# A change to a kernel

A Trainium2 kernel in raw Bass. Each change is traced through the code before it is run; then its result is given, and at the end why.

## The inputs

From the reference program:

~~~python
kernel_name = 'mk_dlrm_tower_d1_rec_r8_a25f33'
~~~

The reference program's inputs, by name, type and shape:

~~~text
dense_ctx: float32 [512, 16]
ids: int32 [512, 32]
tbl_0: float32 [125000, 64]
tbl_1: float32 [125000, 64]
tbl_2: float32 [125000, 64]
tbl_3: float32 [1250, 64]
tbl_4: float32 [1000, 64]
tbl_5: float32 [12500, 64]
tbl_6: float32 [12500, 64]
tbl_7: float32 [12500, 64]
tbl_8: float32 [1250, 64]
tbl_9: float32 [1250, 64]
tbl_10: float32 [1000, 64]
tbl_11: float32 [1250, 64]
tbl_12: float32 [1250, 64]
tbl_13: float32 [1000, 64]
tbl_14: float32 [1250, 64]
tbl_15: float32 [1250, 64]
tbl_16: float32 [1000, 64]
tbl_17: float32 [1250, 64]
tbl_18: float32 [1250, 64]
tbl_19: float32 [1000, 64]
tbl_20: float32 [1250, 64]
tbl_21: float32 [1250, 64]
tbl_22: float32 [1250, 64]
tbl_23: float32 [1250, 64]
tbl_24: float32 [1250, 64]
tbl_25: float32 [12500, 64]
tbl_26: float32 [1250, 64]
tbl_27: float32 [12500, 64]
tbl_28: float32 [12500, 64]
tbl_29: float32 [1250, 64]
tbl_30: float32 [12500, 64]
tbl_31: float32 [1250, 64]
W_top1: float32 [272, 512]
b_top1: float32 [512]
W_top2: float32 [512, 256]
b_top2: float32 [256]
W_top3: float32 [256, 1]
L0_rec_W0: float32 [128, 1024]
L0_rec_b0: float32 [128]
L0_rec_W1: float32 [128, 4096]
L0_rec_b1: float32 [128]
~~~

## The kernel

This version passes the check below.

~~~python
import concourse.bass as bass
from concourse import mybir
from contextlib import ExitStack
import numpy as np
B = 512
M = 32
D = 64
O = 128
HALF = M // 2
SHIFTS = 4
LAST = 4
PAIRS = SHIFTS * HALF + LAST
GRAM = HALF // 2
COLS = PAIRS + GRAM + 1
VCOLS = PAIRS + 1
UNIT = 32
SUB = UNIT // 2
GROUP = 8
UNITS = B // UNIT
SLOTS = 8
ROW_SLOTS = 4
AHEAD = 4
PER_GATHER = 128 // M
TILES = UNIT // PER_GATHER
TOP1, TOP2 = 512, 256
DENSE = 16
BANK = 512
W1_PARTS = (0, 2, 8, 16, 24, 32)
def build(nc, table, ids, base, w1t, w0p, w0x, w0g, cin_b, top1, top1d, top2, top3, b_top, dense, out):
    F32, I32 = mybir.dt.float32, mybir.dt.int32
    ALU, ACT = mybir.AluOpType, mybir.ActivationFunctionType
    with ExitStack() as ctx:
        def sb(name, cols, dt=F32):
            return ctx.enter_context(nc.sbuf_tensor(name, [128, cols], dt))
        def sem(name):
            return ctx.enter_context(nc.semaphore(name))
        def at(t, col, dims, part=0, parts=128):
            row = t[:, :].ap[0][0]
            return bass.AP(t[:, :].tensor, part * row + col, [[row, parts]] + dims)
        t_sb = sb("t_sb", SLOTS * COLS * UNIT)
        coef = sb("coef", VCOLS * O)
        coef_t_at = SLOTS // 2 * COLS * UNIT
        rows = sb("rows", ROW_SLOTS * TILES * D)
        prod = [sb(f"prod{n}", SUB // 2 * 4 * COLS) for n in range(4)]
        xx = [sb(f"xx{n}", SUB * 2 * M) for n in range(2)]
        w1_sb = sb("w1_sb", M * O)
        w0p_sb = sb("w0p_sb", 4 * VCOLS)
        w0x_sb = sb("w0x_sb", 2 * 2 * HALF * HALF)
        w0g_sb = w0x_sb
        ident = sb("ident", 128)
        fold4 = sb("fold4", 3 * UNIT)
        acc_sb = [sb(f"acc_sb{n}", 2 * O) for n in range(2)]
        cin_bias = sb("cin_bias", 4)
        top_bias = sb("top_bias", 6)
        top3_sb = sb("top3_sb", 2)
        idx = sb("idx", UNITS * TILES, I32)
        cross = coef
        pair_in, cross_in, base_in = 0, 2 * 4 * VCOLS, 2 * 4 * VCOLS + 4 * HALF * HALF
        ids_in = base_in + idx.shape[1]
        top1_at, top1d_at = 0, 2 * TOP1
        top2_at = top1d_at + 128
        dense_at = top2_at + 4 * TOP2
        z_at = dense_at + B
        hid1, hid2 = prod[0:2], prod[2]
        psum = ctx.enter_context(nc.psum_tensor("psum", [128, 8 * BANK], F32))
        def bank(n, col=0, cols=BANK, part=0, parts=128):
            return psum[part:part + parts, n * BANK + col:n * BANK + col + cols]
        XT = 0
        SPARE = 1
        TG = 2
        ACC = 6
        Z = SPARE
        L1 = XT
        L3 = TG + 2
        C_BANKS = (ACC, ACC + 1, SPARE, TG)
        W_BANKS = (ACC, ACC + 1, SPARE)
        ids_in_sb = sem("ids_in_sb")
        w0p_in_sb, w0x_in_sb = sem("w0p_in_sb"), sem("w0x_in_sb")
        w1_in_sb = [sem(f"w1_in_sb{n}") for n in range(len(W1_PARTS) - 1)]
        small_in_sb = sem("small_in_sb")
        top_in_sb = sem("top_in_sb")
        w0g_in_sb = sem("w0g_in_sb")
        idx_ready = sem("idx_ready")
        ident_zero, ident_ready = sem("ident_zero"), sem("ident_ready")
        gathered = [sem(f"gathered{s}") for s in range(ROW_SLOTS)]
        xt_done = sem("xt_done")
        xx_ready = sem("xx_ready")
        gram_ready = sem("gram_ready")
        prod_ready = sem("prod_ready")
        fills_ready = sem("fills_ready")
        w0_ready = sem("w0_ready")
        bias_ready = sem("bias_ready")
        t_done = sem("t_done")
        t_copied = [sem(f"t_copied{p}") for p in range(2)]
        cin_done = sem("cin_done")
        acc_copied = sem("acc_copied")
        z_done, z_copied = sem("z_done"), sem("z_copied")
        fold4_step, fold4_ready = sem("fold4_step"), sem("fold4_ready")
        u_done = sem("u_done")
        u_pairs = sem("u_pairs")
        u_cross = sem("u_cross")
        fold_step = sem("fold_step")
        coef_tr = sem("coef_tr")
        coef_ready = [sem(f"coef_ready{n}") for n in range(2)]
        l1_done, l1_ready = sem("l1_done"), sem("l1_ready")
        l2_done, l2_ready = sem("l2_done"), sem("l2_ready")
        l3_done, l3_ready = sem("l3_done"), sem("l3_ready")
        stored = sem("stored")
        W_PARTS = [(16, 17, 19, 21), (21, 22, 24, 26), (26, 28, 30, 32)]
        TOP_DMAS = 3 + 2 * TOP1 // 128
        W_ROWS = 10
        V_GROUPS = -(-VCOLS // 4)
        COPIER = [n % 3 // 2 for n in range(V_GROUPS)]
        def wait(eng, s, n):
            if n > 0:
                eng.wait_ge(s, n)
        block = ctx.enter_context(nc.Block())
        @block.sync
        def _(sp):
            sp.dma_start(at(t_sb, ids_in, [[1, idx.shape[1]]]).bitcast(I32), ids).then_inc(ids_in_sb, 16)
            sp.dma_start(at(t_sb, pair_in, [[1, 2 * 4 * VCOLS]]), w0p).then_inc(w0p_in_sb, 16)
            for n, (x0, x1) in enumerate(zip(W1_PARTS, W1_PARTS[1:])):
                sp.dma_start(w1_sb[:, x0 * O:x1 * O], w1t[:, x0 * O:x1 * O]).then_inc(w1_in_sb[n], 16)
            sp.dma_start(cin_bias[:, 0:2], cin_b).then_inc(small_in_sb, 16)
            sp.dma_start(top_bias[:, :], b_top).then_inc(small_in_sb, 16)
            sp.wait_ge(u_done, 2 * M)
            sp.dma_start(w0g_sb[:, :], w0g).then_inc(w0g_in_sb, 16)
            sp.dma_start(w1_sb[:, top1_at:top1_at + 2 * TOP1], top1).then_inc(top_in_sb, 16)
            sp.dma_start(w1_sb[:, top2_at:top2_at + 4 * TOP2], top2).then_inc(top_in_sb, 16)
            sp.dma_start(top3_sb[:, :], top3).then_inc(top_in_sb, 16)
            for j in range(TOP1 // 128):
                sp.dma_start(w1_sb[32 * j:32 * j + DENSE, top1d_at:top1d_at + 128], top1d[:, 128 * j:128 * (j + 1)])\
                    .then_inc(top_in_sb, 16)
                sp.dma_start(w1_sb[32 * j:32 * j + DENSE, dense_at:dense_at + B], dense).then_inc(top_in_sb, 16)
            sp.wait_ge(l3_ready, 2)
            row = prod[3][:, :].ap[0][0]
            sp.dma_start(out, bass.AP(prod[3][:, :].tensor, 0, [[32 * row, 4], [1, B // 4]])).then_inc(stored, 16)
            sp.wait_ge(stored, 16)
        def copier(group, p):
            return int(p == 1 and group % 2 == 1 and group // 4 != AHEAD - 1)
        def copied(n, groups):
            return sum(copier(i, p) == n for i in range(groups) for p in range(2))
        def transpose_rows(pe, u):
            s = u % ROW_SLOTS
            pe.wait_ge(gathered[s], (u // ROW_SLOTS + 1) * 16 * TILES)
            wait(pe, xx_ready, 2 * u)
            wait(pe, gram_ready, 2 * u)
            for t in range(TILES // 2):
                c = (s * TILES + 2 * t) * D
                last = pe.matmul(bank(XT, 128 * t, 128), rows[:, c:c + 2 * D], ident[:, :],
                                 is_transpose=True, start=True, stop=True)
            last.then_inc(xt_done, 1)
        def t_group(pe, u, v):
            g = v // 2
            if v % 2 == 0:
                pe.wait_ge(gram_ready, 2 * u + g + 1)
                pe.wait_ge(prod_ready, 2 * u + g + 1)
            for n in range(2):
                wait(pe, t_copied[n], copied(n, 4 * u + v - 1))
            for n in range(2):
                for p in range(2):
                    j = 4 * (v % 2) + 2 * p + n
                    x, y = (SUB // 2 * g + j) * 2 * M + HALF, 4 * j * COLS
                    for k in range(2):
                        for r in range(2):
                            last = pe.matmul(bank(TG + 2 * (v % 2) + r, 2 * n * COLS, 2 * COLS, 32 * (2 * p + k), M),
                                             xx[u % 2][D * r:D * (r + 1), x:x + M],
                                             prod[2 * (u % 2) + g][D * r:D * (r + 1),
                                                                   y + 2 * k * COLS:y + 2 * (k + 1) * COLS],
                                             start=True, stop=True)
            last.then_inc(t_done, 1)
        def t_at(u):
            return u % SLOTS * COLS * UNIT
        def copy_t(eng, copy, n, u, v):
            for p in range(2):
                if copier(4 * u + v, p) != n:
                    continue
                if SLOTS // 2 <= u < SLOTS:
                    eng.wait_ge(coef_tr, V_GROUPS)
                wait(eng, cin_done, u - SLOTS + 1)
                eng.wait_ge(t_done, 4 * u + v + 1)
                for e in range(2):
                    src = at(psum, (TG + 2 * (v % 2)) * BANK + e * COLS, [[1, COLS], [BANK, 2], [2 * COLS, 2]], D * p, D)
                    dst = at(t_sb, t_at(u) + v * GROUP + 4 * p, [[UNIT, COLS], [2, 2], [1, 2]], D * e, D)
                    last = copy(dst, src)
                last.then_inc(t_copied[n], 1)
        def act_copy_t(act, u, v):
            copy_t(act, lambda o, i: act.activation(o, i, ACT.Copy), 0, u, v)
        def dve_copy_t(dve, u, v):
            copy_t(dve, dve.tensor_copy, 1, u, v)
        def act_xx(act, u, g):
            act.wait_ge(xt_done, u + 1)
            wait(act, t_done, 4 * (u - 1))
            src = at(psum, XT * BANK + g * SUB // 2 * M, [[HALF, SUB], [0, 2], [1, HALF]])
            dst = at(xx[u % 2], g * SUB // 2 * 2 * M, [[M, SUB], [HALF, 2], [1, HALF]])
            act.activation(dst, src, ACT.Copy).then_inc(xx_ready, 1)
        def act_gram(act, u, g):
            act.wait_ge(xt_done, u + 1)
            wait(act, t_done, 4 * (u - 2) + 2 * (g + 1))
            src = at(psum, XT * BANK + g * SUB // 2 * M, [[HALF, SUB], [GRAM, 2], [1, GRAM]])
            dst = at(prod[2 * (u % 2) + g], PAIRS, [[2 * COLS, SUB], [COLS, 2], [1, GRAM]])
            act.activation(dst, src, ACT.Copy).then_inc(gram_ready, 1)
        def products(dve, u, g, part=None):
            p, x, x0 = prod[2 * (u % 2) + g], xx[u % 2], g * SUB // 2 * 2 * M
            if part in (None, 0):
                dve.wait_ge(xx_ready, 2 * u + g + 1)
                wait(dve, t_done, 4 * (u - 2) + 2 * (g + 1))
            for e in range(2):
                if part in (None, e):
                    last = dve.tensor_tensor(at(p, e * COLS, [[2 * COLS, SUB], [HALF, SHIFTS], [1, HALF]]),
                                             at(x, x0, [[M, SUB], [0, SHIFTS], [1, HALF]]),
                                             at(x, x0 + SHIFTS * e, [[M, SUB], [1, SHIFTS], [1, HALF]]), ALU.mult)
            if part in (None, 2):
                last = dve.tensor_tensor(at(p, SHIFTS * HALF, [[2 * COLS, SUB], [COLS, 2], [1, LAST]]),
                                         at(x, x0, [[M, SUB], [LAST, 2], [1, LAST]]),
                                         at(x, x0 + HALF // 2, [[M, SUB], [LAST, 2], [1, LAST]]), ALU.mult)
                last.then_inc(prod_ready, 1)
            return last
        def weight_products(pe, x):
            if x in W1_PARTS:
                pe.wait_ge(w1_in_sb[W1_PARTS.index(x)], 16)
            k, y = divmod(x, HALF)
            w = w1_sb[:, x * O:(x + 1) * O]
            if x == 0:
                pe.wait_ge(w0_ready, 1)
            wait(pe, u_cross, x - 1)
            pe.matmul(bank(W_BANKS[2 * x % 3], 0, 4 * VCOLS), w, w0p_sb[:, :], start=True, stop=True)\
                .then_inc(u_done, 1)
            c = (2 * k * HALF + y) * HALF
            if x == 0:
                pe.wait_ge(w0_ready, 2)
            wait(pe, u_pairs, x)
            pe.matmul(bank(W_BANKS[(2 * x + 1) % 3], 0, HALF * HALF), w, w0x_sb[:, c:c + HALF * HALF],
                      start=True, stop=True).then_inc(u_done, 1)
        def copy_pairs(act, x):
            act.wait_ge(u_done, 2 * x + 1)
            src = at(psum, W_BANKS[2 * x % 3] * BANK, [[VCOLS, 4], [1, VCOLS]])
            act.activation(at(t_sb, coef_t_at + x, [[M, 4], [128, VCOLS]]), src, ACT.Copy).then_inc(u_pairs, 1)
        def copy_cross(dve, x):
            dve.wait_ge(u_done, 2 * x + 2)
            dve.tensor_copy(cross[:, x * HALF * HALF:(x + 1) * HALF * HALF],
                            bank(W_BANKS[(2 * x + 1) % 3], 0, HALF * HALF)).then_inc(u_cross, 1)
        XS, KS = HALF * HALF, HALF ** 3
        def add_cross(eng, e, i, k, dims, src, src_dims):
            dst = coef_t_at + i * 128 + 2 * M * e + HALF + HALF * k
            return eng.tensor_tensor(at(t_sb, dst, dims), at(t_sb, dst, dims), at(cross, src, src_dims), ALU.add)
        def fold_first(eng, shifts, step):
            for e in range(2):
                mine = [s for s in shifts if s // SHIFTS == e]
                for k in range(2 if mine else 0):
                    last = add_cross(eng, e, mine[0] % SHIFTS * HALF, k,
                                     [[HALF * 128, len(mine)], [128, HALF], [1, HALF]],
                                     k * KS + mine[0] * HALF, [[HALF, len(mine)], [XS, HALF], [1, HALF]])
            for e in range(2 if 0 in shifts else 0):
                last = add_cross(eng, e, SHIFTS * HALF, 0, [[HALF, 2], [128, LAST], [1, HALF]],
                                 LAST * e * XS + HALF // 2 * HALF, [[KS, 2], [XS, LAST], [1, HALF]])
            last.then_inc(step, 1)
        def fold_second(eng, shifts, step):
            for s in shifts:
                e, i = divmod(s, SHIFTS)
                for h, n in ((0, HALF - s), (HALF - s, s)) if s else ():
                    last = add_cross(eng, e, i * HALF + h, 0, [[HALF, 2], [128, n], [1, HALF]],
                                     (h + s) % HALF * XS + (HALF - s) * HALF, [[KS, 2], [XS, n], [1, HALF]])
            for e in range(2 if 0 in shifts else 0):
                last = add_cross(eng, e, SHIFTS * HALF, 0, [[HALF, 2], [128, LAST], [1, HALF]],
                                 (HALF // 2 + LAST * e) * XS + HALF // 2 * HALF, [[KS, 2], [XS, LAST], [1, HALF]])
            last.then_inc(step, 1)
        def transpose_coef(pe, n):
            if n < HALF and n % 4 == 0:
                pe.wait_ge(fold_step, 2 + n // 4)
            if n >= 4:
                pe.wait_ge(coef_ready[COPIER[n - 4]], COPIER[:n - 3].count(COPIER[n - 4]))
            for i in range(4 * n, min(4 * n + 4, VCOLS)):
                c = coef_t_at + i * 128
                last = pe.matmul(bank(C_BANKS[n % 4], (i - 4 * n) * 128, 128), t_sb[:, c:c + 128],
                                 ident[:, :], is_transpose=True, start=True, stop=True)
            last.then_inc(coef_tr, 1)
        def copy_coef(eng, copy, n):
            if n == COPIER.index(COPIER[n]):
                eng.wait_ge(fold_step, 1 + SHIFTS)
            c = min(4, VCOLS - 4 * n) * O
            eng.wait_ge(coef_tr, n + 1)
            copy(coef[:, 4 * n * O:4 * n * O + c], bank(C_BANKS[n % 4], 0, c)).then_inc(coef_ready[COPIER[n]], 1)
        STEPS = UNITS - AHEAD
        PARTS = 4 * (UNITS - 1) // STEPS
        def acc(u):
            return (ACC + u % 2) * BANK
        def cin_part(pe, u, part):
            if part == 0:
                for n in range(2):
                    pe.wait_ge(t_copied[n], copied(n, 4 * (u + 1)))
                wait(pe, acc_copied, u - 1)
                for n in range(2):
                    pe.wait_ge(coef_ready[n], COPIER.count(n))
                for i in range(GRAM):
                    cin_tile(pe, u, i % 4, 0, PAIRS + i, w0g_sb[:, i * O:(i + 1) * O], i < 4, i >= GRAM - 4)
            for i in range(VCOLS * part // 4, VCOLS * (part + 1) // 4):
                last = cin_tile(pe, u, i % 4, 1, i if i < PAIRS else COLS - 1, coef[:, i * O:(i + 1) * O],
                                i < 4, i >= VCOLS - 4)
            if part == 3:
                last.then_inc(cin_done, 1)
        def cin_tile(pe, u, j, n, col, w, start, stop):
            c = t_at(u) + col * UNIT
            return pe.matmul(at(psum, acc(u) + n * O, [[1, O]], UNIT * j, UNIT), t_sb[:, c:c + UNIT], w,
                             start=start, stop=stop, tile_position=(0, UNIT * j))
        def copy_acc(eng, copy, u):
            eng.wait_ge(cin_done, u + 1)
            wait(eng, z_done, u - 1)
            copy(acc_sb[u % 2][:, :], at(psum, acc(u), [[1, 2 * O]])).then_inc(acc_copied, 1)
        def fold_z(pe, u):
            pe.wait_ge(acc_copied, u + 1)
            if u == 0:
                pe.wait_ge(fold4_ready, 1)
            wait(pe, z_copied, u)
            for n in range(2):
                last = pe.matmul(bank(Z, n * UNIT, UNIT), acc_sb[u % 2][:, n * O:(n + 1) * O],
                                 fold4[:, 0:UNIT], start=True, stop=True)
            last.then_inc(z_done, 1)
        def copy_z(act, u):
            act.wait_ge(z_done, u + 1)
            for n in range(2):
                last = act.activation(at(w1_sb, z_at + n * B + u * UNIT, [[1, UNIT]]),
                                      bank(Z, n * UNIT, UNIT),
                                      ACT.Identity, bias=cin_bias[:, 2 + n:3 + n])
            last.then_inc(z_copied, 1)
        def ended(u, g):
            n = PARTS * (u - AHEAD)
            return [x for x in range(UNITS - 1) if (n <= 4 * x + 3 < n + 2 if g else n - PARTS + 2 <= 4 * x + 3 < n)]
        def late(u):
            return u >= UNITS - 4
        @block.gpsimd
        def _(pool):
            pool.memset(ident[:, :], 0.0).then_inc(ident_zero, 1)
            pool.wait_ge(ident_zero, 1)
            pool.affine_select(out=ident[:, :], in_=ident[:, :], compare_op=ALU.not_equal, fill=1.0, base=0,
                               pattern=[[-1, 128]], channel_multiplier=1).then_inc(ident_ready, 1)
            pool.wait_ge(idx_ready, 1)
            for u in range(UNITS):
                s = u % ROW_SLOTS
                if u >= ROW_SLOTS:
                    pool.wait_ge(xt_done, u - ROW_SLOTS + 1)
                for n in range(TILES):
                    c = (s * TILES + n) * D
                    g = u * TILES + n
                    pool.indirect_dma_start(rows[:, c:c + D], None, table[:, :],
                                            bass.IndirectOffsetOnAxis(ap=idx[:, g:g + 1], axis=0))\
                        .then_inc(gathered[s], 16)
        @block.tensor
        def _(pe):
            pe.wait_ge(ident_ready, 1)
            for n in range(10):
                pe.matmul(bank(TG, 0, 128), ident[:, :], ident[:, :], start=True, stop=True)
            def weights(start, end):
                for x in range(start, end):
                    weight_products(pe, x)
            def l1_dense(pe, j):
                pe.matmul(bank(L1 + j), w1_sb[32 * j:32 * j + DENSE, top1d_at:top1d_at + 128],
                          w1_sb[32 * j:32 * j + DENSE, dense_at:dense_at + B], start=True, stop=False)
            weights(0, W_ROWS)
            transpose_rows(pe, 0)
            weights(W_ROWS, W_PARTS[0][0])
            transpose_rows(pe, 1)
            pe.wait_ge(fills_ready, 1)
            for u, (x0, x1, x2, x3) in enumerate(W_PARTS):
                t_group(pe, u, 0)
                t_group(pe, u, 1)
                weights(x0, x1)
                t_group(pe, u, 2)
                weights(x1, x2)
                t_group(pe, u, 3)
                weights(x2, x3)
                transpose_rows(pe, u + 2)
            for v in range(4):
                t_group(pe, AHEAD - 1, v)
            pe.wait_ge(u_pairs, M)
            pe.wait_ge(u_cross, M)
            for n in range(V_GROUPS):
                if n == C_BANKS.index(TG):
                    for p in range(2):
                        pe.wait_ge(t_copied[p], copied(p, AHEAD * 4 - 1))
                transpose_coef(pe, n)
                if n == V_GROUPS - 4:
                    transpose_rows(pe, AHEAD + 1)
            n = max(n for n in range(V_GROUPS) if C_BANKS[n % 4] == TG)
            pe.wait_ge(coef_ready[COPIER[n]], COPIER[:n + 1].count(COPIER[n]))
            pe.wait_ge(w0g_in_sb, 16)
            def parts(start, end):
                for n in range(start, end):
                    cin_part(pe, n // 4, n % 4)
                    if n % 4 == 3 and n > 4:
                        fold_z(pe, n // 4 - 1)
            for u in range(AHEAD, UNITS):
                p = PARTS * (u - AHEAD)
                t_group(pe, u, 0)
                t_group(pe, u, 1)
                parts(p, p + 2)
                t_group(pe, u, 2)
                t_group(pe, u, 3)
                if u + 2 < UNITS and not late(u + 2):
                    transpose_rows(pe, u + 2)
                if u + 1 < UNITS and late(u + 1):
                    transpose_rows(pe, u + 1)
                parts(p + 2, p + PARTS)
            last_u = UNITS - 1
            pe.wait_ge(top_in_sb, TOP_DMAS * 16)
            pe.wait_ge(xx_ready, 2 * UNITS)
            pe.wait_ge(gram_ready, 2 * UNITS)
            for n in range(2):
                pe.wait_ge(t_copied[n], copied(n, UNITS * 4 - 1))
            cin_part(pe, last_u, 0)
            cin_part(pe, last_u, 1)
            fold_z(pe, last_u - 1)
            cin_part(pe, last_u, 2)
            cin_part(pe, last_u, 3)
            for j in range(TOP1 // 128):
                if j != Z - L1:
                    l1_dense(pe, j)
            fold_z(pe, last_u)
            pe.wait_ge(z_copied, UNITS)
            l1_dense(pe, Z - L1)
            for n in range(2):
                for j in range(TOP1 // 128):
                    c = top1_at + n * TOP1 + 128 * j
                    last = pe.matmul(bank(L1 + j), w1_sb[:, c:c + 128], w1_sb[:, z_at + n * B:z_at + (n + 1) * B],
                                     start=False, stop=(n == 1))
                    if n == 1:
                        last.then_inc(l1_done, 1)
            for j in range(TOP2 // 128):
                for n in range(TOP1 // 128):
                    if j == 0:
                        pe.wait_ge(l1_ready, n + 1)
                    c = top2_at + n * TOP2 + 128 * j
                    last = pe.matmul(bank(ACC + j), w1_sb[:, c:c + 128],
                                     hid1[n // 2][:, n % 2 * B:(n % 2 + 1) * B], start=(n == 0), stop=(n == 3))
                last.then_inc(l2_done, 1)
            for n in range(TOP2 // 128):
                pe.wait_ge(l2_ready, n + 1)
                for j in range(4):
                    c = n * B + j * B // 4
                    last = pe.matmul(bank(L3, 0, B // 4, 32 * j, 1), top3_sb[:, n:n + 1],
                                     hid2[:, c:c + B // 4], start=(n == 0), stop=(n == 1), tile_position=(0, 32 * j))
            last.then_inc(l3_done, 1)
        @block.scalar
        def _(act):
            def pairs(start, end):
                for x in range(start, end):
                    copy_pairs(act, x)
            act.dma_start(at(t_sb, base_in, [[1, idx.shape[1]]]).bitcast(I32), base).then_inc(ids_in_sb, 16)
            act.dma_start(at(t_sb, cross_in, [[1, 4 * HALF * HALF]]), w0x).then_inc(w0x_in_sb, 16)
            def rows_pieces(u):
                return [(f, u, g) for f in (act_xx, act_gram) for g in range(2)]
            def piece(pieces, n):
                for f, u, g in pieces[:n]:
                    f(act, u, g)
                del pieces[:n]
            pairs(0, W_ROWS)
            pieces = rows_pieces(0)
            piece(pieces, 2)
            for x in range(W_ROWS, W_PARTS[0][0]):
                pairs(x, x + 1)
                piece(pieces, 1)
            for u, (x0, x1, x2, x3) in enumerate(W_PARTS):
                pieces = rows_pieces(u + 1)
                piece(pieces, 2)
                act_copy_t(act, u, 0)
                piece(pieces, 1)
                act_copy_t(act, u, 1)
                for x in range(x0, x3):
                    if x == x1:
                        act_copy_t(act, u, 2)
                    if x == x2:
                        act_copy_t(act, u, 3)
                    pairs(x, x + 1)
                    piece(pieces, 1)
            for v in range(4):
                act_copy_t(act, AHEAD - 1, v)
                if v == 1:
                    act_xx(act, AHEAD, 0)
            pieces = rows_pieces(AHEAD)[1:]
            for n in range(V_GROUPS):
                if COPIER[n] == 0:
                    copy_coef(act, lambda o, i: act.activation(o, i, ACT.Copy), n)
                    piece(pieces, 1)
            for g in range(2):
                act_xx(act, AHEAD + 1, g)
            act.wait_ge(bias_ready, 1)
            act.wait_ge(u_done, 2 * M)
            for u in range(AHEAD, UNITS):
                for g in range(2):
                    act_copy_t(act, u, 2 * g)
                    act_copy_t(act, u, 2 * g + 1)
                    if u + 1 < UNITS and not late(u + 1):
                        act_gram(act, u + 1, g)
                    for x in ended(u, g):
                        if x > 0:
                            copy_z(act, x - 1)
                if u + 2 < UNITS and not late(u + 2):
                    act_xx(act, u + 2, 0)
                    act_xx(act, u + 2, 1)
                if u + 1 < UNITS and late(u + 1):
                    for g in range(2):
                        act_xx(act, u + 1, g)
                        act_gram(act, u + 1, g)
            for x in range(UNITS - 3, UNITS):
                copy_z(act, x)
            for j in range(TOP1 // 128):
                act.wait_ge(l1_done, j + 1)
                act.activation(hid1[j // 2][:, j % 2 * B:(j % 2 + 1) * B], bank(L1 + j), ACT.Relu,
                               bias=top_bias[:, j:j + 1]).then_inc(l1_ready, 1)
            for j in range(TOP2 // 128):
                act.wait_ge(l2_done, j + 1)
                act.activation(hid2[:, j * B:(j + 1) * B], bank(ACC + j), ACT.Relu,
                               bias=top_bias[:, 4 + j:5 + j]).then_inc(l2_ready, 1)
            act.wait_ge(l3_done, 1)
            for j in range(2):
                last = act.activation(at(prod[3], 0, [[1, B // 4]], 32 * j, 1), bank(L3, 0, B // 4, 32 * j, 1), ACT.Copy)
            last.then_inc(l3_ready, 1)
        @block.vector
        def _(dve):
            dve.wait_ge(ids_in_sb, 32)
            n = idx.shape[1]
            dve.tensor_tensor(idx[:, :], at(t_sb, ids_in, [[1, n]]).bitcast(I32),
                              at(t_sb, base_in, [[1, n]]).bitcast(I32), ALU.add).then_inc(idx_ready, 1)
            dve.wait_ge(w0p_in_sb, 16)
            n = 4 * VCOLS
            dve.tensor_tensor(w0p_sb[:, :], t_sb[:, pair_in:pair_in + n], t_sb[:, pair_in + n:pair_in + 2 * n],
                              ALU.add).then_inc(w0_ready, 1)
            dve.wait_ge(w0x_in_sb, 16)
            n = HALF * HALF
            dve.tensor_tensor(at(w0x_sb, 0, [[2 * n, 2], [n, 2], [1, n]]), at(t_sb, cross_in, [[n, 2], [0, 2], [1, n]]),
                              at(t_sb, cross_in + 2 * n, [[n, 2], [0, 2], [1, n]]), ALU.add).then_inc(w0_ready, 1)
            def cross_copies(start, end):
                for x in range(start, end):
                    copy_cross(dve, x)
            for n in range(8):
                cross_copies(n, n + 1)
                last = dve.memset(at(prod[n // 2], COLS * (1 + SUB * (n % 2)) - 1, [[COLS, SUB]]), 1.0)
            last.then_inc(fills_ready, 1)
            dve.wait_ge(fills_ready, 1)
            cross_copies(8, W_ROWS)
            for n in range(6):
                products(dve, 0, n // 3, n % 3)
                cross_copies(W_ROWS + n, W_ROWS + n + 1)
            for u, (x0, x1, x2, x3) in enumerate(W_PARTS):
                products(dve, u + 1, 0, 0)
                dve_copy_t(dve, u, 1)
                cross_copies(x0, x1)
                products(dve, u + 1, 0, 1)
                cross_copies(x1, x2)
                products(dve, u + 1, 0, 2)
                products(dve, u + 1, 1, 0)
                dve_copy_t(dve, u, 3)
                cross_copies(x2, x2 + 1)
                products(dve, u + 1, 1, 1)
                cross_copies(x2 + 1, x3)
                products(dve, u + 1, 1, 2)
            dve.wait_ge(u_pairs, M)
            dve.wait_ge(u_cross, M)
            fold_first(dve, range(2 * SHIFTS), fold_step)
            dve.wait_ge(fold_step, 1)
            for i in range(SHIFTS):
                fold_second(dve, (i, SHIFTS + i), fold_step)
            copies = [n for n in range(V_GROUPS) if COPIER[n] == 1]
            for n in range(6):
                products(dve, AHEAD, n // 3, n % 3)
                for m in copies[n:n + 1]:
                    copy_coef(dve, dve.tensor_copy, m)
            dve.wait_ge(ident_ready, 1)
            dve.tensor_tensor(at(fold4, UNIT, [[UNIT, 2], [1, UNIT]]), at(ident, 0, [[UNIT, 2], [1, UNIT]]),
                              at(ident, 2 * UNIT, [[UNIT, 2], [1, UNIT]]), ALU.add).then_inc(fold4_step, 1)
            dve.wait_ge(fold4_step, 1)
            dve.tensor_tensor(fold4[:, 0:UNIT], fold4[:, UNIT:2 * UNIT], fold4[:, 2 * UNIT:3 * UNIT], ALU.add)\
                .then_inc(fold4_ready, 1)
            dve.wait_ge(small_in_sb, 32)
            dve.tensor_scalar(cin_bias[:, 2:4], cin_bias[:, 0:2], float(D), None, ALU.mult).then_inc(bias_ready, 1)
            for u in range(AHEAD, UNITS):
                for g in range(2):
                    dve_copy_t(dve, u, 2 * g + 1)
                    if u + 1 < UNITS and not late(u + 1):
                        products(dve, u + 1, g)
                    for x in ended(u, g):
                        copy_acc(dve, dve.tensor_copy, x)
                if u + 1 < UNITS and late(u + 1):
                    for g in range(2):
                        products(dve, u + 1, g)
            copy_acc(dve, dve.tensor_copy, UNITS - 2)
            copy_acc(dve, dve.tensor_copy, UNITS - 1)
            dve.wait_ge(l3_done, 1)
            for j in range(2, 4):
                last = dve.tensor_copy(at(prod[3], 0, [[1, B // 4]], 32 * j, 1), bank(L3, 0, B // 4, 32 * j, 1))
            last.then_inc(l3_ready, 1)
def _pairs():
    out = np.zeros((2, 2, PAIRS, 2), np.int64)
    for e in range(2):
        for k in range(2):
            at = [(h, (h + s) % HALF) for s in range(SHIFTS * e, SHIFTS * (e + 1)) for h in range(HALF)]
            at += [(h, h + HALF // 2) for h in range(LAST * e, LAST * (e + 1))]
            out[e, k] = np.array(at) + HALF * k
    return out.reshape(4, PAIRS, 2)
def kernel(**inputs):
    import concourse.bacc as bacc
    from concourse import mybir as _mybir
    from concourse.bass_utils import run_bass_kernel_spmd
    a = {name: np.asarray(x) for name, x in inputs.items()}
    tables = [a[f"tbl_{f}"] for f in range(M)]
    starts = np.cumsum([0] + [t.shape[0] for t in tables])[:-1].astype(np.int32)
    ids = a["ids"].reshape(UNITS, TILES // 2, 2, 2, 2, M).transpose(2, 4, 5, 0, 1, 3).reshape(128, -1)
    base = np.ascontiguousarray(np.broadcast_to(np.tile(starts, PER_GATHER)[:, None], ids.shape))
    w0 = a["L0_rec_W0"].reshape(O, M, M)
    w1 = a["L0_rec_W1"].reshape(O, M, O)
    pairs = _pairs()
    w0p = np.zeros((O, 2, 4, VCOLS), w0.dtype)
    w0p[:, 0, :, :PAIRS] = w0[:, pairs[..., 0], pairs[..., 1]]
    other = pairs[..., 0] != pairs[..., 1]
    w0p[:, 1, :, :PAIRS][:, other] = w0[:, pairs[..., 1], pairs[..., 0]][:, other]
    w0p[:, 0, 0, PAIRS] = a["L0_rec_b0"]
    lo, hi = slice(0, HALF), slice(HALF, M)
    w0x = np.stack([w0[:, lo, hi], w0[:, hi, lo], w0[:, hi, lo].transpose(0, 2, 1), w0[:, lo, hi].transpose(0, 2, 1)], axis=1)
    w0g = w0.reshape(O, M, 2, 2, GRAM).transpose(3, 2, 1, 4, 0).reshape(128, GRAM * O)
    arrays = {
        "table": np.concatenate(tables, axis=0),
        "ids": ids,
        "base": base,
        "w1t": w1.transpose(2, 1, 0).reshape(O, M * O),
        "w0p": w0p.reshape(O, -1),
        "w0x": w0x.reshape(O, -1),
        "w0g": w0g,
        "cin_b": np.stack([a["L0_rec_b0"], a["L0_rec_b1"]], axis=1),
        "top1": a["W_top1"][:2 * O].reshape(2, O, TOP1).transpose(1, 0, 2).reshape(O, -1),
        "top1d": a["W_top1"][2 * O:],
        "top2": a["W_top2"].reshape(4, 128, TOP2).transpose(1, 0, 2).reshape(128, -1),
        "top3": a["W_top3"].reshape(2, 128).T,
        "b_top": np.concatenate([a["b_top1"].reshape(4, 128), a["b_top2"].reshape(2, 128)], axis=0).T,
        "dense": a["dense_ctx"].T,
    }
    arrays = {name: np.ascontiguousarray(x) for name, x in arrays.items()}
    nc = bacc.Bacc("TRN2", target_bir_lowering=False, num_devices=1)
    args = [nc.dram_tensor(name, x.shape, _mybir.dt.from_np(x.dtype), kind="ExternalInput").ap()
            for name, x in arrays.items()]
    out = nc.dram_tensor("out", (4, B // 4), _mybir.dt.float32, kind="ExternalOutput").ap()
    build(nc, *args, out)
    r = run_bass_kernel_spmd(nc, [arrays], core_ids=[0])
    return r.results[0]["out"].reshape(B, 1)
~~~

## The check

Each version is built for the chip and then run in the instruction-level simulator with its race detector on. The run must end, and the outputs must be finite and agree with the reference within bounds. A version can fail by a data race, a semaphore race, a deadlock, NaN or inf, wrong values, a read of memory that it has not written, or a refusal by the build. The simulator fills memory that was never written with NaN and refuses most reads of bytes that still belong to an earlier tile.

## Change 1, to the kernel above

~~~diff
--- before.py
+++ after.py
@@ -136,10 +136,8 @@
             row = prod[3][:, :].ap[0][0]
             sp.dma_start(out, bass.AP(prod[3][:, :].tensor, 0, [[32 * row, 4], [1, B // 4]])).then_inc(stored, 16)
             sp.wait_ge(stored, 16)
-        def copier(group, p):
-            return int(p == 1 and group % 2 == 1 and group // 4 != AHEAD - 1)
         def copied(n, groups):
-            return sum(copier(i, p) == n for i in range(groups) for p in range(2))
+            return (groups + 1 - n) // 2
         def transpose_rows(pe, u):
             s = u % ROW_SLOTS
             pe.wait_ge(gathered[s], (u // ROW_SLOTS + 1) * 16 * TILES)
@@ -155,35 +153,35 @@
             if v % 2 == 0:
                 pe.wait_ge(gram_ready, 2 * u + g + 1)
                 pe.wait_ge(prod_ready, 2 * u + g + 1)
-            for n in range(2):
-                wait(pe, t_copied[n], copied(n, 4 * u + v - 1))
-            for n in range(2):
-                for p in range(2):
-                    j = 4 * (v % 2) + 2 * p + n
-                    x, y = (SUB // 2 * g + j) * 2 * M + HALF, 4 * j * COLS
-                    for k in range(2):
+            wait(pe, t_copied[v % 2], 2 * u + v // 2)
+            for n in range(GROUP // 2):
+                j = (v % 2) * GROUP // 2 + n
+                x = (SUB // 2 * g + j) * 2 * M + HALF
+                for k in range(2):
+                    for e in range(2):
+                        y = (4 * j + 2 * k + e) * COLS
                         for r in range(2):
-                            last = pe.matmul(bank(TG + 2 * (v % 2) + r, 2 * n * COLS, 2 * COLS, 32 * (2 * p + k), M),
+                            last = pe.matmul(bank(TG + 2 * (v % 2) + r, n * COLS, COLS, 32 * (2 * e + k), M),
                                              xx[u % 2][D * r:D * (r + 1), x:x + M],
-                                             prod[2 * (u % 2) + g][D * r:D * (r + 1),
-                                                                   y + 2 * k * COLS:y + 2 * (k + 1) * COLS],
+                                             prod[2 * (u % 2) + g][D * r:D * (r + 1), y:y + COLS],
                                              start=True, stop=True)
             last.then_inc(t_done, 1)
         def t_at(u):
             return u % SLOTS * COLS * UNIT
         def copy_t(eng, copy, n, u, v):
-            for p in range(2):
-                if copier(4 * u + v, p) != n:
-                    continue
-                if SLOTS // 2 <= u < SLOTS:
-                    eng.wait_ge(coef_tr, V_GROUPS)
-                wait(eng, cin_done, u - SLOTS + 1)
-                eng.wait_ge(t_done, 4 * u + v + 1)
-                for e in range(2):
-                    src = at(psum, (TG + 2 * (v % 2)) * BANK + e * COLS, [[1, COLS], [BANK, 2], [2 * COLS, 2]], D * p, D)
-                    dst = at(t_sb, t_at(u) + v * GROUP + 4 * p, [[UNIT, COLS], [2, 2], [1, 2]], D * e, D)
-                    last = copy(dst, src)
-                last.then_inc(t_copied[n], 1)
+            if (0 if u == AHEAD - 1 else v % 2) != n:
+                return
+            if v % 2 != n and v == 1:
+                eng.wait_ge(t_copied[1], 2 * u)
+            if v == 1 and u == AHEAD:
+                eng.wait_ge(t_copied[1], 2 * u)
+            if SLOTS // 2 <= u < SLOTS:
+                eng.wait_ge(coef_tr, V_GROUPS)
+            wait(eng, cin_done, u - SLOTS + 1)
+            eng.wait_ge(t_done, 4 * u + v + 1)
+            src = at(psum, (TG + 2 * (v % 2)) * BANK, [[1, COLS], [BANK, 2], [COLS, GROUP // 2]])
+            dst = at(t_sb, t_at(u) + v * GROUP // 2, [[UNIT, COLS], [SUB, 2], [1, GROUP // 2]])
+            copy(dst, src).then_inc(t_copied[v % 2], 1)
         def act_copy_t(act, u, v):
             copy_t(act, lambda o, i: act.activation(o, i, ACT.Copy), 0, u, v)
         def dve_copy_t(dve, u, v):
@@ -604,7 +602,7 @@
     a = {name: np.asarray(x) for name, x in inputs.items()}
     tables = [a[f"tbl_{f}"] for f in range(M)]
     starts = np.cumsum([0] + [t.shape[0] for t in tables])[:-1].astype(np.int32)
-    ids = a["ids"].reshape(UNITS, TILES // 2, 2, 2, 2, M).transpose(2, 4, 5, 0, 1, 3).reshape(128, -1)
+    ids = a["ids"].reshape(UNITS, 2, TILES // 2, PER_GATHER, M).transpose(3, 4, 0, 2, 1).reshape(128, -1)
     base = np.ascontiguousarray(np.broadcast_to(np.tile(starts, PER_GATHER)[:, None], ids.shape))
     w0 = a["L0_rec_W0"].reshape(O, M, M)
     w1 = a["L0_rec_W1"].reshape(O, M, O)
~~~

### Trace

1. The diff, hunk by hunk.
- `copier` goes, and `copied(n, groups)` becomes `(groups + 1 - n) // 2`.
- `t_group` waits on `t_copied[v % 2]` alone. It issues four n × two k × two e × two r matmuls, each COLS wide, into banks TG+2(v%2)+r at partitions 32(2e+k).
- `copy_t` makes one 128-partition copy per group and increments `t_copied[v % 2]`. Odd groups go to DVE, except those of u=3, which go to ACT. Two extra waits order the engines.
- The host permutation of `ids` changes.

2. Constants: HALF=16, PAIRS=68, GRAM=8, COLS=77, SUB=16, GROUP=8, TILES=8, PER_GATHER=4, AHEAD=4. One group now fills columns 0 to 4·77=308 of each of two banks, under 512, so every output fits one bank.

3. Do the matmuls read the right products? `products` writes stride 2·COLS over SUB entries, with e at COLS. Sample j therefore holds four blocks at (4j+2k+e)·77. The new `y = (4 * j + 2 * k + e) * COLS` is that block. The old code sent the pair e=0,1 of one k side by side and the copy moved e to partition D·e. Now partition 32(2e+k)=64e+32k is written directly, the same final place. For v=0, j is 0..3; for v=1, `1*8//2 + n` gives 4..7; v=2 and v=3 repeat this with g=1. The x offset keeps its form, so M columns from HALF cover k0 and k1 as before. All 8 samples of each g are reached for both r.

4. Does the copy cover exactly what was written? Source: 128 partitions, 77 columns, banks TG+2(v%2) and the next, four n at step 77. All four quadrants are written by (e,k)=(0,0),(0,1),(1,0),(1,1). Destination: `v * GROUP // 2` = 0, 4, 8, 12, then r at 16 and n at 1. The groups give columns 0-3/16-19, 4-7/20-23, 8-11/24-27, 12-15/28-31. All 32 sample slots of each column are filled once. Both operands have three free dims, as many as the removed ones; PSUM is only read, by ACT and DVE, in fp32, and the output is SBUF. Nothing is unwritten and nothing is out of range.

5. Does sample order match the dense context and the output? The destination position is 16r+4v+n = 16r+8g+j. `transpose_rows` puts tile 2t+r into partitions D·r and columns 128t+32p+m, so the sample index in XT is 4t+p = 8g+j. The position is thus 16r+4t+p. The new ids reshape has axes (u, r, t, p, m) with sample 32u+16r+4t+p; `transpose(3, 4, 0, 2, 1)` gives (p, m, u, t, r), hence partition 32p+m and column 8u+2t+r. The gather uses `g = u * TILES + n` with n=2t+r. They agree. `base` takes its shape from ids and repeats starts over p, so m stays the inner partition index.

6. PSUM accumulation bits: every matmul here is `start=True, stop=True`, with no accumulation across them. Many share a bank × quadrant on disjoint columns; the Trainium skill's PSUM page says a first-matmul flag clears bits, not data, so earlier columns survive. Row tiles r=0 and r=1 write different banks, so the row-tile collision on that page does not arise. Column tiles in one bank are in distinct quadrants.

7. Bank reuse: group 4u+v writes the banks of group 4u+v−2. Same-parity groups before it number 2u + v//2. For u=0, v=2: t_copied[0]≥1; for u=3, v=3: t_copied[1]≥7; for u=15, v=3: ≥31. Each group increments once. Old waits also covered the other parity, up to group v−3; the PE already met that wait at group v−1, so no order disappears.

8. Do ACT and DVE collide on a bank? Even groups use banks 2,3 (ACT), odd groups 4,5 (DVE), and at u=3 ACT takes both in turn. The PE writes a pair only after its copy is counted. No two engines meet there.

9. Semaphore race on t_copied[1], which two engines raise. DVE gives 1..6 (u=0..2). ACT's copy for u=3, v=1 enters `v % 2 != n and v == 1` and waits for 6. Its v=3 copy follows on the same queue, giving 7 and 8. DVE at u=4, v=1 waits for 2·4=8, then counts on. Increments are serialized at both handovers. t_copied[0] comes from ACT alone.

10. Who calls the copies? `dve_copy_t` is called for v=1,3 in u=0..2 and u≥4, never u=3. ACT calls all v for every u, and for u=3 takes all four. Each group is copied exactly once.

11. The `copied` users: `copied(p, 15)` is 8 and 7, so groups 0..14 are done before coefficient transposes use bank TG; group 15 lies in banks 4,5, clear of C_BANKS 6,7,1,2. For cin, `4*(u+1)` gives 2u+2 on both. At the end, 63 gives 32 and 31, and the last cin wait, 64, gives 32 and 32, freeing L1 and L3 banks.

12. Can the new waits deadlock? ACT's wait for 6 needs DVE's (2,3) copy. Before that copy DVE needs products of unit 3, whose xx pieces ACT issues before its u=2 copies. DVE's wait for 8 needs ACT's (3,3) copy, which precedes ACT's coefficient copies and needs only t_done 16. PE's `t_group(3, 3)` needs 7, from ACT's (3,1). No cycle. In late units, DVE copies (u,1) before any `copy_acc`, so `t_group(u, 3)` can proceed.

13. Outside u=3, ACT's copies no longer wait for odd groups. Do its neighbours rely on that? `act_xx` and `act_gram` carry their own t_done waits, `copy_pairs` its u_done, `copy_z` its z_done. The slot guards remain: coef_tr for u=4..7, cin_done≥u−7 afterward. Slot 0's staged inputs at columns 0..1831 are read by DVE before w0_ready and idx_ready, which PE's path to t_done already follows.

14. Weighing: layout, ids order, counts and handovers all agree. The riskiest access is the u=3 odd-group copy given wholly to ACT on a semaphore otherwise owned by DVE; `eng.wait_ge(t_copied[1], 2 * u)` closes both handovers. The version is forecast to pass.

Verdict before the run: it passes the check (chance of passing: 94 in 100).

### Result

The version passed the check. It also gave the right result on a Trainium2 chip.

## Why change 1 passed

A near version deadlocked:

~~~text
DeadlockException: Deadlock detected!
simulate(): machine quiescent with 46 timeline(s) still parked — deadlock:
  core 0 I-1170: parked on SemWait { wait: SyncWait { sync_type: semaphore, id: 127, ant_name: Some("t_copied1"), wait_mode: sem_ge_imm, wait_value: Some(7), wait_reg: None }, receive_overhead_ns: 29 }
  core 0 I-308: parked on SemWait { wait: SyncWait { sync_type: semaphore, id: 118, ant_name: Some("xt_done"), wait_mode: sem_ge_imm, wait_value: Some(6), wait_reg: None }, receive_overhead_ns: 8 }
[cut]
~~~

From that version to this one:

~~~diff
--- before.py
+++ after.py
@@ -170,6 +170,10 @@
             return u % SLOTS * COLS * UNIT
         def copy_t(eng, copy, n, u, v):
-            if v % 2 != n:
+            if (0 if u == AHEAD - 1 else v % 2) != n:
                 return
+            if v % 2 != n and v == 1:
+                eng.wait_ge(t_copied[1], 2 * u)
+            if v == 1 and u == AHEAD:
+                eng.wait_ge(t_copied[1], 2 * u)
             if SLOTS // 2 <= u < SLOTS:
                 eng.wait_ge(coef_tr, V_GROUPS)
@@ -178,5 +182,5 @@
             src = at(psum, (TG + 2 * (v % 2)) * BANK, [[1, COLS], [BANK, 2], [COLS, GROUP // 2]])
             dst = at(t_sb, t_at(u) + v * GROUP // 2, [[UNIT, COLS], [SUB, 2], [1, GROUP // 2]])
-            copy(dst, src).then_inc(t_copied[n], 1)
+            copy(dst, src).then_inc(t_copied[v % 2], 1)
         def act_copy_t(act, u, v):
             copy_t(act, lambda o, i: act.activation(o, i, ACT.Copy), 0, u, v)
~~~

The place that could most easily break is the odd groups of unit 3. `dve_copy_t` is called for units 0 to 2 and again from `AHEAD`, never for unit 3. `if (0 if u == AHEAD - 1 else v % 2) != n` gives those groups to ACT, which calls all four.

The near version had `if v % 2 != n`, so ACT returned for (3,1) and (3,3). DVE had raised `t_copied[1]` six times, twice for each of units 0 to 2. In `t_group(3, 3)`, PE waits for 2·3 + 3//2 = 7. The message shows `t_copied1` parked at `Some(7)`. Its `xt_done` wait for 6 is likely a consequence: only units 0 to 4 are transposed before that point.

The increment on `t_copied[v % 2]` matters too. With `n`, ACT's odd copies would raise `t_copied[0]`, leaving the 7 unmet (not run).

Two engines now raise one semaphore. ACT waits for 6 before (3,1), and DVE waits for 8 before (4,1), so every count has one meaning. The near version had neither wait, and its message says nothing about a race. The rule comes from the code: each wait value must be reached by increments the printed loops issue.

The trace in hindsight. Steps 9 and 10 decided it: DVE gives 1 to 6, ACT gives 7 and 8, and each group is copied once. Step 12 named the wait for 7 at `t_group(3, 3)`, exactly the one the near version left unmet. Recounting the slots, the waits of 1, 7 and 31, the counts 8 and 7, and the final 32 and 32 confirms them. The pass settles the deadlock doubt of step 12 and the layout doubts of steps 3 to 5 for the tested input; the separate chip run also gave the right result. No step rested on left-out lines.

To carry over. When copies are split between engines by group parity, list for each unit which engine's loop really calls the copy, and count the increments against the consumer's waits. Where one unit goes to the other engine on a shared semaphore, check a wait at both handovers.
